# A change to a kernel

A Trainium2 kernel in Tile for eight cores. Each change is traced through the code before it is run; then its result is given, and at the end why.

## The inputs

From the reference program:

~~~python
kernel_name = 'mk_conv_preact_d2_conv_nchw64_e1c7c7'
def setup_float32(seed: int = 0):
    np.random.seed(seed)
    _w = jnp.asarray
    def _rec_inputs():
        import jax
        import jax.numpy as jnp
        _gk = jax.random.key(0)
        x = -0.0006537 + 1.001 * jax.random.normal(jax.random.fold_in(_gk, 1), (4, 64, 96, 96), jnp.float32)
        return x
    x = _rec_inputs()
    def _L0_conv_setup():
        import jax, jax.numpy as jnp
        import numpy as np
        key = jax.random.key(0)
        ks = jax.random.split(key, 10)
        B, C, H, W = (4, 64, 96, 96)
        C8 = C // 8
        R = C // 16
        s = 0.05
        return {'x': jax.random.normal(ks[0], (B, C, H, W), dtype=jnp.float32), 'wq': jax.random.normal(ks[1], (C8, C), dtype=jnp.float32) * s, 'bq': jnp.zeros((C8,), dtype=jnp.float32), 'wk': jax.random.normal(ks[2], (C8, C), dtype=jnp.float32) * s, 'bk': jnp.zeros((C8,), dtype=jnp.float32), 'wv': jax.random.normal(ks[3], (C, C), dtype=jnp.float32) * s, 'bv': jnp.zeros((C,), dtype=jnp.float32), 'ca_w1': jax.random.normal(ks[4], (R, C), dtype=jnp.float32) * s, 'ca_w2': jax.random.normal(ks[5], (C, R), dtype=jnp.float32) * s}
    _L0_conv_all = _L0_conv_setup()
    _L0_conv_in = {k: v for k, v in _L0_conv_all.items() if k in ('wq', 'bq', 'wk', 'bk', 'wv', 'bv', 'ca_w1', 'ca_w2', )}
    del _L0_conv_all
    def _L1_conv_setup():
        import jax, jax.numpy as jnp
        import numpy as np
        key = jax.random.key(0)
        ks = jax.random.split(key, 5)
        B, C_in, C_out, H, W, k = (16, 64, 64, 256, 256, 16)
        scale = 1.0 / (C_in * C_out)
        return {'u': jax.random.normal(ks[0], (B, C_in, H, W), dtype=jnp.float32), 'W_pos_re': scale * jax.random.normal(ks[1], (C_in, C_out, k, k), dtype=jnp.float32), 'W_pos_im': scale * jax.random.normal(ks[2], (C_in, C_out, k, k), dtype=jnp.float32), 'W_neg_re': scale * jax.random.normal(ks[3], (C_in, C_out, k, k), dtype=jnp.float32), 'W_neg_im': scale * jax.random.normal(ks[4], (C_in, C_out, k, k), dtype=jnp.float32)}
    _L1_conv_all = _L1_conv_setup()
    _L1_conv_in = {k: v for k, v in _L1_conv_all.items() if k in ('W_pos_re', 'W_pos_im', 'W_neg_re', 'W_neg_im', )}
    del _L1_conv_all
    return {
        "x": x,
        "L0_conv_wq": _L0_conv_in["wq"],
        "L0_conv_bq": _L0_conv_in["bq"],
        "L0_conv_wk": _L0_conv_in["wk"],
        "L0_conv_bk": _L0_conv_in["bk"],
        "L0_conv_wv": _L0_conv_in["wv"],
        "L0_conv_bv": _L0_conv_in["bv"],
        "L0_conv_ca_w1": _L0_conv_in["ca_w1"],
        "L0_conv_ca_w2": _L0_conv_in["ca_w2"],
        "L1_conv_W_pos_re": _L1_conv_in["W_pos_re"],
        "L1_conv_W_pos_im": _L1_conv_in["W_pos_im"],
        "L1_conv_W_neg_re": _L1_conv_in["W_neg_re"],
        "L1_conv_W_neg_im": _L1_conv_in["W_neg_im"],
    }
def setup_inputs():
    return {k: jnp.asarray(v).astype(jnp.bfloat16) for k, v in setup_float32(0).items()}
~~~

## The kernel

This version passes the check below. Lines that stand in the diff are not repeated here, as marked.

~~~python
import numpy as np
import ml_dtypes
import concourse.bass as bass
from concourse import mybir
from concourse.kernels.custom_comms import mesh
AF = mybir.ActivationFunctionType
OP = mybir.AluOpType
AX = mybir.AxisListType
ET = mybir.EngineType
BF = mybir.dt.bfloat16
F32 = mybir.dt.float32
I32 = mybir.dt.int32
G8 = [list(range(8))]
NPIX = 9216
ROWS = 1152
EPS = 1e-5
def input_shard_spec():
    ax = ("core_a", "core_b", "hbm")
    return {k: (None, None, ax, None) for k in ("L1_conv_W_pos_re", "L1_conv_W_pos_im", "L1_conv_W_neg_re", "L1_conv_W_neg_im")}
def _tables():
    m = np.arange(64)
    pn, khl, kw = m // 32, (m // 16) % 2, m % 16
    j = np.arange(8)
    kh = 2 * j[:, None] + khl[None, :] + 80 * pn[None, :]
    pos = np.arange(ROWS)
    F = np.zeros((8, 128, 9, 8, 2, 64), np.float32)
    G = np.zeros((8, 2, 32, 2, 8, ROWS), np.float32)
    cw = np.where(kw == 0, 1.0, 2.0) / 96.0
    for r in range(8):
        P = r * ROWS + pos
        h, w = P // 96, P % 96
        n = (kh[:, :, None] * h + kw[None, :, None] * w) % 96
        th = 2 * np.pi * n / 96.0
        c, s = np.cos(th), np.sin(th)
        F[r, :, :, :, 0, :] = (c / 96.0).transpose(2, 0, 1).reshape(9, 128, 8, 64).transpose(1, 0, 2, 3)
        F[r, :, :, :, 1, :] = (-s / 96.0).transpose(2, 0, 1).reshape(9, 128, 8, 64).transpose(1, 0, 2, 3)
        gc = (c * cw[None, :, None]).transpose(1, 0, 2).reshape(32, 2, 8, ROWS)
        gs = (-s * cw[None, :, None]).transpose(1, 0, 2).reshape(32, 2, 8, ROWS)
        G[r, :, :, 0] = gc.transpose(1, 0, 2, 3)
        G[r, :, :, 1] = gs.transpose(1, 0, 2, 3)
    F = F.reshape(8, 128, 9 * 1024).astype(ml_dtypes.bfloat16)
    G = G.reshape(8, 128, 8 * ROWS).astype(ml_dtypes.bfloat16)
    p = np.arange(128)
    gm = 0.25 * (((p[:, None] % 64) // 2) == ((p[None, :] % 64) // 2))
    fold = ((p[:, None] % 64) == (p[None, :] % 64)).astype(np.float32)
    cst = np.concatenate([gm, 0.5 * fold, fold / NPIX, fold], axis=1).astype(np.float32)
    cb = np.zeros((8, 128, 256), np.float32)
    cb[:, :, 0:128] = np.eye(128)
    cb[0, :, 128] = 96.0
    return F, G, cst, cb.astype(ml_dtypes.bfloat16)
class Kern:
    def __init__(self, tc, ins, outs, pools):
        self.tc, self.nc, self.ins, self.out = tc, tc.nc, ins, outs[0]
        self.cp, self.xp, self.kp, self.sp, self.smp, self.attp, self.ep, self.accp, self.sidep = pools
        self.final = False
    def side(self, dt=F32):
        n = 512 if dt == F32 else 1024
# ... lines 58 to 103 stand in the diff
        F, G, cst, cb = _tables()
        self.Fd = nc.inline_tensor(F, name="tabF")
# ... lines 106 to 137 stand in the diff
        nc.sync.dma_start(out=self.F[:].rearrange("p a b -> p (a b)"), in_=self.Fd[bass.ds(self.pid_sp, 1), :, :].squeeze(0))
        nc.sync.dma_start(out=self.G[:].rearrange("p a b -> p (a b)"), in_=self.Gd[bass.ds(self.pid_sp, 1), :, :].squeeze(0))
# ... lines 140 to 146 stand in the diff
        self.wv32 = cp.tile([128, 64], F32, name="wv32")
        self.w132 = cp.tile([128, 4], F32, name="w132")
        self.w232 = cp.tile([4, 128], F32, name="w232")
        for t in (self.wvbd, self.wk01, self.wqrep, self.wk32, self.wq32):
            nc.gpsimd.memset(t[:], 0.0)
    def setup_w(self):
        nc = self.nc
        ident = self.cb[:, 0:128]
        self.ident = ident
        ps = self.ep.tile([128, 3072], BF, name="e")
        nc.tensor.transpose(ps[0:65, 0:84], self.wn[0:84, 0:65], ident[0:84, 0:84])
        nc.tensor.transpose(ps[64:128, 1024 : 1024 + 84], self.wn[0:84, 0:64], ident[0:84, 0:84], tile_position=(0, 64))
# ... lines 159 to 176 stand in the diff
            xt, xo = self.x0
# ... lines 178 to 191 stand in the diff
        gs = self.small(4, "gs")
        nc.vector.tensor_copy(gs[:], ps[:, 0:4])
        r1 = self.inv_std(gs[:, 0:1], gs[:, 1:2], "n1")
# ... lines 195 to 221 stand in the diff
            else:
# ... lines 223 to 252 stand in the diff
            nc.vector.tensor_tensor(
                vT[:, 4 * e : 4 * e + 4].rearrange("p j h c -> p (j h) c"),
                p[:].rearrange("p (j c) -> p j c", c=64),
# ... lines 256 to 285 stand in the diff
        kT, qT = st["kT"], st["qT"]
# ... lines 287 to 308 stand in the diff
                nc.tensor.matmul(acc[64 * h : 64 * h + 64, :], lhsT=w, rhs=atts[h][:, 512 * g : 512 * g + 512], start=(i == 0 and g == 0), stop=(i == 23 and g == 2), tile_position=(0, 64 * h))
    def av_c(self, st, cc, att):
        nc, acc, vT = self.nc, st["acc"], st["vT"]
        for i4 in range(4):
            for g in range(3):
                kt = 24 * g + 4 * cc + i4
                w = vT[:, kt % 36, kt // 36, :]
                o = 512 * g + 128 * i4
                for h in range(2):
                    nc.tensor.matmul(acc[64 * h : 64 * h + 64, 0:64], lhsT=w, rhs=att[:, o + 64 * h : o + 64 * h + 64], start=(cc == 0 and i4 == 0 and g == 0), stop=(cc == 5 and i4 == 3 and g == 2), tile_position=(0, 64 * h))
    def evac(self, st, lo, n):
        nc = self.nc
        if lo == 0:
            st["o"] = self.sp.tile([128, 576], BF, name="o")
            st["sa"] = self.small(4, "sa")
            st["sc"] = self.small(4, "sc")
        s = st["sa"] if lo == 0 else st["sc"]
        nc.vector.scalar_tensor_tensor(st["o"][:, lo : lo + n], st["xo"][:, lo : lo + n], st["r1"], st["acc"][:, 0:n], OP.mult, OP.add, accum_out=s[:, 0:1])
    def stats(self, st, lo, n):
        nc = self.nc
# ... lines 329 to 337 stand in the diff
        ps = self.side(BF)
        if main:
            for i in range(4):
                nc.tensor.transpose(ps[:, 128 * i : 128 * i + 128], src[:, 128 * i : 128 * i + 128], id_)
        if tail:
            for h in range(2):
                p = slice(64 * h, 64 * h + 64)
                nc.tensor.transpose(ps[p, 512:576], src[p, 512:576], id_[p, p], tile_position=(64 * h, 64 * h))
        if main:
            nc.vector.tensor_copy(TT[:, 0:8, k, :].rearrange("p (h i) c -> p i h c", h=2), ps[:, 0:512].rearrange("p (i h c) -> p i h c", h=2, c=64))
        if tail:
            nc.vector.tensor_copy(TT[:, 8, k, :], ps[:, 512:576])
    def tail(self, b, st):
        nc, tc = self.nc, self.tc
        TT = self.sp.tile([128, 9, 2, 64], BF, name="TT")
# ... lines 353 to 381 stand in the diff
        yield ("wait", 4)
        rst = rec[:, :, 64:68]
        sg = self.small(4, "sg")
        nc.vector.tensor_reduce(sg[:, 0:3], rst[:, :, 0:3].rearrange("p r k -> p k r"), axis=AX.X, op=OP.add)
        nc.vector.tensor_reduce(sg[:, 3:4], rst[:, :, 3:4].rearrange("p r k -> p k r"), axis=AX.X, op=OP.max)
        ps = self.side()
# ... lines 388 to 428 stand in the diff
        nc.vector.tensor_mul(gd[0:64, :], s[0:64, :], r2[0:64, :])
        nc.vector.tensor_copy(gd[64:128, :], r2[64:128, :])
        D = self.sp.tile([128, 128], BF, name="D")
        nc.vector.tensor_scalar(D[:], self.cst[:, 384:512], gd[:], None, OP.mult)
        dcv = self.small(1, "dcv")
        nc.vector.tensor_sub(dcv[:], sb1[:], g2[:, 0:1])
# ... lines 435 to 441 stand in the diff
            nc.tensor.matmul(ps[:, 0:128], lhsT=D[:], rhs=recb[:, r, :], start=False, stop=(r == 7))
        U = self.sp.tile([128, 64, 2], BF, name="U")
# ... lines 444 to 459 stand in the diff
            nc.tensor.transpose(ps[p, 0:64], vm[p, :], self.ident[p, p], tile_position=(64 * h, 64 * h))
        vh = self.sp.tile([128, 64], BF, name="vh")
# ... lines 462 to 479 stand in the diff
                nc.tensor.matmul(ps[64 * h : 64 * h + 64, 0:64], lhsT=va[:, r, :], rhs=self.G[:, r, 1024 + 64 * h : 1088 + 64 * h], start=(r == 0), stop=(r == 7), tile_position=(0, 64 * h))
# ... lines 481 to 500 stand in the diff
            for v in g:
                if v == "mark":
                    return
        to_mark(preps[0])
        es = [self.echunk(sts[0], 0), self.echunk(sts[0], 1)]
        to_mark(preps[0])
# ... lines 507 to 550 stand in the diff
                    drain_p()
                if c + 2 < 54:
# ... lines 553 to 561 stand in the diff
                if c == 47:
                    self.evac(st, 0, 512)
                    st["acc"] = self.accp.tile([128, 512], F32, name="acc")
                    tq.append([self.tail(b, st), slot + 1])
                if c == 53:
# ... lines 567 to 573 stand in the diff
                pass
def kernel(tc, ins, outs):
    with (
        tc.sbuf_pool(name="cst", bufs=1) as cp,
        tc.sbuf_pool(name="xp", bufs=2) as xp,
        tc.sbuf_pool(name="kp", bufs=2) as kp,
        tc.sbuf_pool(name="sp", bufs=2) as sp,
        tc.sbuf_pool(name="smp", bufs=4) as smp,
        tc.sbuf_pool(name="attp", bufs=5) as attp,
        tc.psum_pool(name="ep", bufs=2) as ep,
        tc.psum_pool(name="accp", bufs=1) as accp,
        tc.psum_pool(name="sidep", bufs=1) as sidep,
    ):
        k = Kern(tc, ins, outs, (cp, xp, kp, sp, smp, attp, ep, accp, sidep))
        with tc.manual_schedule(engines={ET.PE, ET.Activation, ET.DVE, ET.SP}):
            k.run()
~~~

## The check

Each version is built for the chip and then run in the instruction-level simulator with its race detector on. The run must end, and the outputs must be finite and agree with the reference within bounds. A version can fail by a data race, a semaphore race, a deadlock, NaN or inf, wrong values, a read of memory that it has not written, or a refusal by the build. The simulator fills memory that was never written with NaN and refuses most reads of bytes that still belong to an earlier tile. Tile gives a tile its slot at its first write; tiles of one tag take their slots in the order in which the code first writes them, while other ready work may be reordered; a deadlock over slots is found when the kernel is built.

## Change 1, to the kernel above

~~~diff
--- before.py
+++ after.py
@@ -58,46 +58,43 @@
         return self.sidep.tile([128, n], dt, name="side")
     def small(self, n, name, dt=F32, bufs=None):
         return self.smp.tile([128, n], dt, name=name)
-    def rsqrt(self, v, tag):
+    def inv_std(self, gm, ge2, tag):
         nc = self.nc
+        nv = self.small(1, tag + "nv")
+        nc.vector.scalar_tensor_tensor(nv[:], gm, gm, ge2, OP.mult, OP.subtract)
+        n2 = self.small(1, tag + "n2")
+        nc.vector.tensor_scalar(n2[:], nv[:], 0.0, EPS, OP.min, OP.subtract)
         sh = self.small(1, tag + "sh", I32)
-        nc.vector.tensor_scalar(sh[:], v.bitcast(I32), 1, None, OP.logical_shift_right)
+        nc.vector.tensor_scalar(sh[:], n2[:].bitcast(I32), 1, None, OP.logical_shift_right)
         yi = self.small(1, tag + "yi", I32)
-        nc.vector.tensor_scalar(yi[:], sh[:], -1.0, float(0x5F3759DF), OP.mult, OP.add)
+        nc.vector.tensor_scalar(yi[:], sh[:], -1.0, float(0x5F3759DF + 0x40000000), OP.mult, OP.add)
         y = yi[:].bitcast(F32)
-        for k in range(3):
+        for k in range(2):
             a = self.small(1, f"{tag}a{k}")
-            nc.vector.scalar_tensor_tensor(a[:], y, v, y, OP.mult, OP.mult)
+            nc.vector.scalar_tensor_tensor(a[:], y, n2[:], y, OP.mult, OP.mult)
             b = self.small(1, f"{tag}b{k}")
-            nc.vector.tensor_scalar(b[:], a[:], -0.5, 1.5, OP.mult, OP.add)
+            nc.vector.tensor_scalar(b[:], a[:], 0.5, 1.5, OP.mult, OP.add)
             y2 = self.small(1, f"{tag}y{k}")
             nc.vector.tensor_mul(y2[:], y, b[:])
             y = y2[:]
         return y
-    def inv_std(self, gm, ge2, tag):
-        nc = self.nc
-        nv = self.small(1, tag + "nv")
-        nc.vector.scalar_tensor_tensor(nv[:], gm, gm, ge2, OP.mult, OP.subtract)
-        v = self.small(1, tag + "v")
-        nc.vector.tensor_scalar(v[:], nv[:], -1.0, 0.0, OP.mult, OP.max)
-        v2 = self.small(1, tag + "v2")
-        nc.vector.tensor_scalar(v2[:], v[:], EPS, None, OP.add)
-        return self.rsqrt(v2[:], tag)
     def load_x(self, b, first):
         nc = self.nc
         xv = self.ins["x"][b].rearrange("c h w -> c (h w)")
         xt = self.xp.tile([128, 4608], BF, name="xt")
         xo = self.smp.tile([128, 576], BF, name="xo")
-        oeng, pid = (nc.scalar, self.pid_act) if first else (nc.sync, self.pid_sp)
         np_ = 3 if first else 1
         w = 4608 // np_
+        xh = xv.rearrange("c (h j) -> h c j", h=2)
         for k in range(np_):
-            for h in range(2):
-                nc.sync.dma_start(out=xt[64 * h : 64 * h + 64, w * k : w * k + w], in_=xv[:, 4608 * h + w * k : 4608 * h + w * k + w])
-        for h in range(2):
-            oeng.dma_start(out=xo[64 * h : 64 * h + 64, 0:512], in_=xv[:, bass.ds(pid * ROWS + 512 * h, 512)])
-        for h in range(2):
-            oeng.dma_start(out=xo[64 * h : 64 * h + 64, 512:576], in_=xv[:, bass.ds(pid * ROWS + 1024 + 64 * h, 64)])
+            nc.sync.dma_start(out=xt[:, w * k : w * k + w], in_=xh[:, :, w * k : w * k + w])
+        if first:
+            self.pid_sp = nc.sync.partition_id()
+        pid = self.pid_sp
+        xa = xv[:, bass.ds(pid * ROWS, 1024)].rearrange("c (h j) -> h c j", h=2)
+        xc = xv[:, bass.ds(pid * ROWS + 1024, 128)].rearrange("c (h j) -> h c j", h=2)
+        nc.sync.dma_start(out=xo[:, 0:512], in_=xa)
+        nc.sync.dma_start(out=xo[:, 512:576], in_=xc)
         return xt, xo
     def setup_dma(self):
         nc, cp, ins = self.nc, self.cp, self.ins
@@ -106,32 +103,33 @@
         self.Gd = nc.inline_tensor(G, name="tabG")
         cstd = nc.inline_tensor(cst, name="tabC")
         cbd = nc.inline_tensor(cb, name="tabB")
-        self.pid_act = nc.scalar.partition_id()
+        self.cbd = cbd
         self.wn = cp.tile([128, 65], BF, name="wn")
         self.w2n = cp.tile([128, 4], BF, name="w2n")
         self.cst = cp.tile([128, 512], F32, name="cst")
         self.cb = cp.tile([128, 256], BF, name="cb")
-        nc.vector.memset(self.wn[:], 0.0)
-        nc.gpsimd.dma_start(out=self.cst[:], in_=cstd[:, :])
+        self.epst = cp.tile([128, 2], F32, name="epst")
+        nc.gpsimd.memset(self.wn[:], 0.0)
+        nc.gpsimd.memset(self.epst[:, 0:1], EPS)
         pre = "L0_conv_"
-        q = nc.scalar
-        q.dma_start(out=self.cb[:], in_=cbd[bass.ds(self.pid_act, 1), :, :].squeeze(0))
+        q, q2 = nc.scalar, nc.gpsimd
         q.dma_start(out=self.wn[0:64, 0:64], in_=ins[pre + "wv"][:, :])
         q.dma_start(out=self.wn[64:72, 0:64], in_=ins[pre + "wk"][:, :])
         q.dma_start(out=self.wn[72:80, 0:64], in_=ins[pre + "wq"][:, :])
-        q2 = nc.gpsimd
+        q.dma_start(out=self.cb[:, 0:128], in_=nc.inline_tensor(cb[0, :, 0:128], name="tabI")[:, :])
         q2.dma_start(out=self.wn[64:72, 64:65], in_=ins[pre + "bk"][:].unsqueeze(1))
         q2.dma_start(out=self.wn[72:80, 64:65], in_=ins[pre + "bq"][:].unsqueeze(1))
         q2.dma_start(out=self.wn[0:64, 64:65], in_=ins[pre + "bv"][:].unsqueeze(1))
         q2.dma_start(out=self.wn[80:84, 0:64], in_=ins[pre + "ca_w1"][:, :])
+        q2.dma_start(out=self.cst[:], in_=cstd[:, :])
         q2.dma_start(out=self.w2n[0:64, :], in_=ins[pre + "ca_w2"][:, :])
         q2.dma_start(out=self.w2n[64:128, :], in_=ins[pre + "ca_w2"][:, :])
     def late_dma(self):
         nc, cp, ins = self.nc, self.cp, self.ins
-        self.pid_sp = nc.sync.partition_id()
         self.F = cp.tile([128, 9, 1024], BF, name="F")
         self.G = cp.tile([128, 8, ROWS], BF, name="G")
         self.wm = cp.tile([128, 2, 64, 32], BF, name="wm")
+        nc.sync.dma_start(out=self.cb[:, 128:256], in_=self.cbd[bass.ds(self.pid_sp, 1), :, 128:256].squeeze(0))
         for pn, s in enumerate(("pos", "neg")):
             for ri, t in enumerate(("re", "im")):
                 nc.sync.dma_start(out=self.wm[64 * ri : 64 * ri + 64, pn], in_=ins[f"L1_conv_W_{s}_{t}"][:, :, :, :].rearrange("i o h w -> i o (h w)"))
@@ -140,7 +138,7 @@
     def setup_mem(self):
         nc, cp = self.nc, self.cp
         self.wvbd = cp.tile([128, 128], BF, name="wvbd")
-        self.wk01 = cp.tile([128, 16], BF, name="wk01")
+        self.wk01 = cp.tile([128, 64], BF, name="wk01")
         self.wqrep = cp.tile([128, 256], BF, name="wqrep")
         self.wk32 = cp.tile([128, 128], F32, name="wk32")
         self.wq32 = cp.tile([128, 128], F32, name="wq32")
@@ -159,18 +157,21 @@
         nc.tensor.transpose(ps[0:4, 2048 : 2048 + 128], self.w2n[:, 0:4], ident)
         c = nc.vector.tensor_copy
         lo, hi = ps[0:65, 0:84], ps[64:128, 1024 : 1024 + 84]
-        for g in range(3):
-            c(self.wqrep[0:64, 32 * g : 32 * g + 8], lo[0:64, 72:80])
-            c(self.wqrep[64:128, 128 + 32 * g : 128 + 32 * g + 8], hi[:, 72:80])
-            c(self.wk32[0:65, 32 * g : 32 * g + 8], lo[:, 64:72])
-            c(self.wq32[0:65, 32 * g : 32 * g + 8], lo[:, 72:80])
+        def rep3(out, src, n):
+            c(out.rearrange("p (g o) -> p g o", g=n)[:, :, 0:8], src.unsqueeze(1).to_broadcast([src.shape[0], n, 8]))
+        rep3(self.wqrep[0:64, 0:96], lo[0:64, 72:80], 3)
+        rep3(self.wqrep[64:128, 128:224], hi[:, 72:80], 3)
         c(self.wk01[0:64, 0:8], lo[0:64, 64:72])
-        c(self.wk01[64:128, 8:16], hi[:, 64:72])
+        c(self.wk01[64:128, 32:40], hi[:, 64:72])
+        rep3(self.wk32[0:65, 0:96], lo[:, 64:72], 3)
+        rep3(self.wq32[0:65, 0:96], lo[:, 72:80], 3)
+        yield
         c(self.wvbd[0:64, 0:64], lo[0:64, 0:64])
         c(self.wvbd[64:128, 64:128], hi[:, 0:64])
         c(self.wv32[0:65, :], lo[:, 0:64])
         c(self.w132[0:64, :], lo[0:64, 80:84])
         c(self.w232[:], ps[0:4, 2048 : 2048 + 128])
+        yield
     def prep(self, b, st, first):
         nc = self.nc
         if first:
@@ -178,14 +179,31 @@
         else:
             xt, xo = self.load_x(b, False)
         st["xo"] = xo
-        bst = self.sp.tile([128, 9, 6], F32, name="bst")
-        for k in range(9):
-            nc.vector.bn_stats(bst[:, k, :], xt[:, 512 * k : 512 * k + 512])
-            if not first and k % 3 == 2:
-                yield 0
         mv = self.small(2, "mv")
+        if first:
+            bst = self.sp.tile([128, 6, 6], F32, name="bst")
+            asq = self.small(2, "asq")
+            sink = self.sp.tile([128, 1536], BF, name="sink", bufs=1)
+            sw = self.setup_w()
+            nc.scalar.activation(self.epst[:, 1:2], self.epst[:, 0:1], AF.Sigmoid)
+            for k in range(3):
+                nc.vector.bn_stats(bst[:, k, :], xt[:, 512 * k : 512 * k + 512])
+            xm = xt[:, 1536:3072]
+            nc.scalar.activation(sink[:], xm, AF.Copy, scale=1.0 / 4608, accum_out=asq[:, 0:1])
+            nc.scalar.activation(sink[:], xm, AF.Square, scale=4608**-0.5, accum_out=asq[:, 1:2])
+            next(sw)
+            for k in range(3):
+                nc.vector.bn_stats(bst[:, 3 + k, :], xt[:, 3072 + 512 * k : 3584 + 512 * k])
+        else:
+            bst = self.sp.tile([128, 9, 6], F32, name="bst")
+            for k in range(9):
+                nc.vector.bn_stats(bst[:, k, :], xt[:, 512 * k : 512 * k + 512])
+                yield (0, 610)
         nc.vector.bn_aggr(mv[:], bst[:].rearrange("p a b -> p (a b)"))
         nc.vector.scalar_tensor_tensor(mv[:, 1:2], mv[:, 0:1], mv[:, 0:1], mv[:, 1:2], OP.mult, OP.add)
+        if first:
+            nc.vector.scalar_tensor_tensor(mv[:], mv[:], 2.0 / 3, asq[:], OP.mult, OP.add)
+        yield (0, 500, 1)
         ps = self.side()
         nc.tensor.matmul(ps[:, 0:2], lhsT=self.cst[:, 0:128], rhs=mv[:], start=True, stop=True)
         nc.tensor.matmul(ps[:, 2:4], lhsT=self.cst[:, 128:256], rhs=mv[:], start=True, stop=True)
@@ -195,27 +213,28 @@
         b1 = self.small(1, "b1")
         nc.vector.scalar_tensor_tensor(b1[:], gs[:, 0:1], -1.0, r1, OP.mult, OP.mult)
         st["r1"], st["b1"], st["gs"] = r1, b1, gs
-        yield 200
+        yield (100, 2200, 2)
         bx = self.small(1, "bx")
+        wq = self.kp.tile([128, 256], BF, name="wq")
+        nc.vector.tensor_scalar(wq[:], self.wqrep[:], r1, None, OP.mult)
+        wk = self.kp.tile([128, 64], BF, name="wk")
+        nc.vector.tensor_scalar(wk[:], self.wk01[:], r1, None, OP.mult)
         nc.vector.memset(bx[64:65, :], 1.0)
         nc.vector.tensor_copy(bx[0:64, :], b1[0:64, :])
-        wq = self.kp.tile([128, 256], BF, name="wq")
-        nc.vector.tensor_scalar(wq[:], self.wqrep[:], r1, None, OP.mult)
-        wk = self.kp.tile([128, 16], BF, name="wk")
-        nc.vector.tensor_scalar(wk[:], self.wk01[:], r1, None, OP.mult)
-        ps = self.side()
-        nc.tensor.matmul(ps[:, 0:1], lhsT=self.wk32[0:65, :], rhs=bx[0:65, :], start=True, stop=True)
-        nc.tensor.matmul(ps[:, 1:2], lhsT=self.wq32[0:65, :], rhs=bx[0:65, :], start=True, stop=True)
+        yield (0, 400, 1)
         kq = self.small(2, "kqb")
-        nc.vector.tensor_copy(kq[:], ps[:, 0:2])
-        yield 200
         qT = self.kp.tile([128, ROWS], BF, name="qT")
-        kT = self.kp.tile([128, 3072], BF, name="kT")
+        kT = self.kp.tile([96, 3072], BF, name="kT")
         vT = self.kp.tile([128, 36, 2, 64], BF, name="vT")
         st["qT"], st["kT"], st["vT"] = qT, kT, vT
         vst = {}
-        def qpiece(k, use_e=False):
-            p = self.ep.tile([128, 1536], F32, name="e") if use_e else self.side()
+        def biases():
+            ps = self.side()
+            nc.tensor.matmul(ps[:, 0:1], lhsT=self.wk32[0:65, :], rhs=bx[0:65, :], start=True, stop=True)
+            nc.tensor.matmul(ps[:, 1:2], lhsT=self.wq32[0:65, :], rhs=bx[0:65, :], start=True, stop=True)
+            nc.vector.tensor_copy(kq[:], ps[:, 0:2])
+        def qpiece(k, p=None):
+            p = self.side() if p is None else p
             if k < 2:
                 nc.tensor.matmul(p[:, 0:512], lhsT=wq[:, 128 * k : 128 * k + 128], rhs=xo[:, 0:512], start=True, stop=True)
                 o, i = qT[:, 512 * k : 512 * k + 512], p[:, 0:512]
@@ -223,30 +242,35 @@
                 for h in range(2):
                     nc.tensor.matmul(p[:, 64 * h : 64 * h + 64], lhsT=wq[:, 128 * h : 128 * h + 128], rhs=xo[:, 512:576], start=True, stop=True)
                 o, i = qT[:, 1024:1152], p[:, 0:128]
-            if use_e:
-                nc.scalar.activation(o, i, AF.Identity, bias=kq[:, 1:2])
-            else:
-                nc.vector.tensor_scalar(o, i, kq[:, 1:2], None, OP.add)
-        def kpiece(i):
-            p = self.side()
+            yield
+            nc.vector.tensor_scalar(o, i, kq[:, 1:2], None, OP.add)
+            yield
+        def kpiece(i, p=None):
+            p = self.side() if p is None else p
             for g in range(3):
                 pos = 3072 * g + 512 * i
                 h, c0 = pos // 4608, pos % 4608
-                nc.tensor.matmul(p[32 * g : 32 * g + 8, 0:512], lhsT=wk[:, 8 * h : 8 * h + 8], rhs=xt[:, c0 : c0 + 512], start=True, stop=True, tile_position=(0, 32 * g))
-            for g in range(3):
-                nc.vector.tensor_scalar(kT[32 * g : 32 * g + 8, 512 * i : 512 * i + 512], p[32 * g : 32 * g + 8, :], kq[32 * g : 32 * g + 8, 0:1], None, OP.add)
-        def vpiece(e):
-            if not vst:
-                wv = self.kp.tile([128, 128], BF, name="wv")
-                nc.vector.tensor_scalar(wv[:], self.wvbd[:], r1, None, OP.mult)
-                bxb = self.kp.tile([128, 128], F32, name="bxb")
-                nc.vector.tensor_copy(bxb[0:65, :], bx[0:65, :].to_broadcast([65, 128]))
-                p = self.side()
-                nc.tensor.matmul(p[:, 0:64], lhsT=bxb[0:65, :], rhs=self.wv32[0:65, :], start=True, stop=True)
-                vb = self.kp.tile([128, 64], F32, name="vb")
-                nc.vector.tensor_copy(vb[:], p[:, 0:64])
-                vst["wv"], vst["vb"] = wv, vb
+                nc.tensor.matmul(p[32 * g : 32 * g + 32, 0:512], lhsT=wk[:, 32 * h : 32 * h + 32], rhs=xt[:, c0 : c0 + 512], start=True, stop=True, tile_position=(0, 32 * g))
+            yield
+            nc.vector.tensor_scalar(kT[:, 512 * i : 512 * i + 512], p[0:96, 0:512], kq[0:96, 0:1], None, OP.add)
+            yield
+        def both(g):
+            next(g)
+            next(g)
+        def vbias():
+            wv = self.kp.tile([128, 128], BF, name="wv")
+            nc.vector.tensor_scalar(wv[:], self.wvbd[:], r1, None, OP.mult)
+            bxb = self.kp.tile([128, 128], F32, name="bxb")
+            nc.vector.tensor_copy(bxb[0:65, :], bx[0:65, :].to_broadcast([65, 128]))
+            yield
             p = self.side()
+            nc.tensor.matmul(p[:, 0:64], lhsT=bxb[0:65, :], rhs=self.wv32[0:65, :], start=True, stop=True)
+            vb = self.kp.tile([128, 64], F32, name="vb")
+            nc.vector.tensor_copy(vb[:], p[:, 0:64])
+            vst["wv"], vst["vb"] = wv, vb
+            yield
+        def vpiece(e, p=None):
+            p = self.side() if p is None else p
             for k in range(4):
                 jj = 4 * e + k
                 nc.tensor.matmul(p[:, 128 * k : 128 * k + 128], lhsT=xt[:, 128 * jj : 128 * jj + 128], rhs=vst["wv"][:], start=True, stop=True)
@@ -256,30 +280,49 @@
                 vst["vb"][:].unsqueeze(1).to_broadcast([128, 8, 64]),
                 OP.add,
             )
-        qpiece(0, first)
-        yield 280
-        kpiece(0)
-        yield 280
-        qpiece(1, first)
-        yield 280
         if first:
+            eb = self.ep.tile([128, 1536], F32, name="e")
+            q0, k0, q1 = qpiece(0, eb[:, 0:512]), kpiece(0, eb[:, 512:1024]), qpiece(1, eb[:, 1024:1536])
+            next(q0)
+            next(k0)
+            biases()
+            next(q1)
+            nc.scalar.activation(kT[:, 0:512], eb[0:96, 512:1024], AF.Identity, bias=kq[0:96, 0:1])
+            next(q0)
+            next(q1)
             yield "mark"
-        for e in (0, 6, 3):
+            next(sw)
+            both(vbias())
+            vpiece(0)
+            vpiece(6, self.accp.tile([128, 512], F32, name="acc"))
+            vpiece(3)
+            yield "mark"
+        else:
+            biases()
+            vb = vbias()
+            next(vb)
+            yield (150, 450, 1)
+            next(vb)
+            yield (150, 200, 1)
+            for g in (qpiece(0), kpiece(0), qpiece(1)):
+                both(g)
+                yield (270, 600, 1)
+        V = (290, 670, 1)
+        K = (290, 600, 1)
+        for e in () if first else (0, 6, 3):
             vpiece(e)
-            yield 330
-        if first:
-            yield "mark"
+            yield V
         for i, es in ((1, (1, 7, 4)), (2, (2, 8, 5))):
-            kpiece(i)
-            yield 280
+            both(kpiece(i))
+            yield K
             for e in es:
                 vpiece(e)
-                yield 330
+                yield V
         for i in (3, 4, 5):
-            kpiece(i)
-            yield 280
-        qpiece(2)
-        yield 130
+            both(kpiece(i))
+            yield K
+        both(qpiece(2))
+        yield (130, 200, 1)
     def echunk(self, st, c):
         nc = self.nc
         e = self.ep.tile([128, 1536], F32, name="e")
@@ -287,22 +330,22 @@
         if c < 48:
             i, blk = c // 2, c % 2
             for g in range(3):
-                r = slice(32 * g, 32 * g + 8)
+                r = slice(32 * g, 32 * g + 32)
                 nc.tensor.matmul(e[:, 512 * g : 512 * g + 512], lhsT=kT[r, 128 * i : 128 * i + 128], rhs=qT[r, 512 * blk : 512 * blk + 512], start=True, stop=True, tile_position=(32 * g, 0))
         else:
             for i4 in range(4):
                 i = 4 * (c - 48) + i4
                 for g in range(3):
-                    r = slice(32 * g, 32 * g + 8)
+                    r = slice(32 * g, 32 * g + 32)
                     nc.tensor.matmul(e[:, 512 * g + 128 * i4 : 512 * g + 128 * i4 + 128], lhsT=kT[r, 128 * i : 128 * i + 128], rhs=qT[r, 1024:1152], start=True, stop=True, tile_position=(32 * g, 0))
         return e
     def act(self, e):
         att = self.attp.tile([128, 1536], BF, name="att")
         self.nc.scalar.activation(att[:], e[:], AF.Sigmoid)
         return att
-    def av_pair(self, st, i, atts):
+    def av_pair(self, st, i, atts, gs):
         nc, acc, vT = self.nc, st["acc"], st["vT"]
-        for g in range(3):
+        for g in gs:
             kt = 24 * g + i
             w = vT[:, kt % 36, kt // 36, :]
             for h in range(2):
@@ -329,9 +372,13 @@
         s = st["sa"] if lo == 0 else st["sc"]
         o, x = st["o"][:, lo : lo + n], st["xo"][:, lo : lo + n]
         j = self.sp.tile([128, 512], BF, name="junk")
+        cost = (0, 100 + n)
         nc.vector.scalar_tensor_tensor(j[:, 0:n], o, 1.0, o, OP.mult, OP.mult, accum_out=s[:, 1:2])
+        yield cost
         nc.vector.scalar_tensor_tensor(j[:, 0:n], o, 1.0, x, OP.mult, OP.mult, accum_out=s[:, 2:3])
+        yield cost
         nc.vector.reduce_max(s[:, 3:4], o, axis=AX.X)
+        yield cost
     def trans(self, st, src, k, main, tail):
         nc, id_ = self.nc, self.ident
         TT = st["TT"]
@@ -353,29 +400,31 @@
         st["TT"] = TT
         o, xo, r1, b1, gs = st["o"], st["xo"], st["r1"], st["b1"], st["gs"]
         self.trans(st, xo, 1, True, True)
-        yield 500
-        self.stats(st, 0, 512)
+        yield (350, 400, 1)
         self.trans(st, o, 0, True, False)
-        yield 400
+        yield (300, 300, 1)
+        yield from self.stats(st, 0, 512)
         while "cdone" not in st:
             yield "idle"
-        self.stats(st, 512, 64)
         self.trans(st, o, 0, False, True)
+        yield (100, 150, 1)
+        for _ in self.stats(st, 512, 64):
+            pass
         pay = self.sp.tile([128, 8, 68], F32, name="pay")
         payb = pay[:, :, 0:64].bitcast(BF)
         s4 = self.small(4, "s4")
         nc.vector.tensor_add(s4[:, 0:3], st["sa"][:, 0:3], st["sc"][:, 0:3])
         nc.vector.tensor_max(s4[:, 3:4], st["sa"][:, 3:4], st["sc"][:, 3:4])
         nc.vector.tensor_copy(pay[:, :, 64:68], s4[:].unsqueeze(1).to_broadcast([128, 8, 4]))
-        yield 100
+        yield (0, 900)
         for q in range(2):
             ps = self.side()
             for t in range(9):
                 nc.tensor.matmul(ps[:], lhsT=TT[:, t].rearrange("p k c -> p (k c)"), rhs=self.F[:, t, 512 * q : 512 * q + 512], start=(t == 0), stop=(t == 8))
                 if t % 2 == 1:
-                    yield 530
+                    yield (530, 0, int(t == 1))
             nc.vector.tensor_copy(payb[:, 4 * q : 4 * q + 4, :], ps[:].rearrange("p (j k) -> p j k", k=128))
-            yield 270
+            yield (270, 600, 1)
         rec = self.sp.tile([128, 8, 68], F32, name="rec")
         recb = rec[:, :, 0:64].bitcast(BF)
         mesh.tile_mesh_alltoall_device(tc, rec[:], pay[:], replica_groups=G8)
@@ -388,41 +437,46 @@
         nc.tensor.matmul(ps[:, 0:3], lhsT=self.cst[:, 256:384], rhs=sg[:, 0:3], start=True, stop=True)
         m3 = self.small(3, "m3")
         nc.vector.tensor_copy(m3[:], ps[:, 0:3])
+        yield (60, 800, 1)
         am = self.small(2, "am")
         nc.vector.tensor_copy(am[0:64, 1:2], sg[64:128, 3:4])
         nc.vector.tensor_max(am[0:64, 1:2], am[0:64, 1:2], sg[0:64, 3:4])
         nc.vector.tensor_copy(am[0:64, 0:1], m3[0:64, 0:1])
         nc.vector.tensor_scalar(am[0:64, :], am[0:64, :], b1[0:64, :], None, OP.add)
-        yield 100
+        yield (0, 900)
         ps = self.side()
         nc.tensor.matmul(ps[0:4, 0:2], lhsT=self.w132[0:64, :], rhs=am[0:64, :], start=True, stop=True)
         hr = self.sp.tile([4, 2], F32, name="hr")
         hs = self.sp.tile([4, 1], F32, name="hs")
         nc.vector.tensor_scalar(hr[:], ps[0:4, 0:2], 0.0, None, OP.max)
         nc.vector.tensor_add(hs[:], hr[:, 0:1], hr[:, 1:2])
+        yield (60, 500, 1)
         mo = self.small(3, "mo")
         nc.vector.tensor_add(mo[:, 0:1], m3[:, 0:1], b1[:])
         t1 = self.small(1, "t1")
         nc.vector.tensor_add(t1[:], mo[:, 0:1], m3[:, 0:1])
         nc.vector.scalar_tensor_tensor(mo[:, 1:2], t1[:], b1[:], m3[:, 1:2], OP.mult, OP.add)
         nc.vector.scalar_tensor_tensor(mo[:, 2:3], gs[:, 2:3], b1[:], m3[:, 2:3], OP.mult, OP.add)
-        yield 100
+        yield (0, 500)
         ps = self.side()
         nc.tensor.matmul(ps[:, 0:1], lhsT=self.w232[:], rhs=hs[:], start=True, stop=True)
         s = self.small(1, "s")
         nc.scalar.activation(s[:], ps[:, 0:1], AF.Sigmoid)
+        yield (60, 0, 1)
+        yield ("wait", 1)
         me = self.small(2, "me")
         nc.vector.scalar_tensor_tensor(me[:, 0:1], mo[:, 0:1], s[:], gs[:, 2:3], OP.mult, OP.add)
         t2 = self.small(1, "t2")
         nc.vector.scalar_tensor_tensor(t2[:], mo[:, 1:2], s[:], mo[:, 2:3], OP.mult, OP.add)
         nc.vector.tensor_add(t2[:], t2[:], mo[:, 2:3])
         nc.vector.scalar_tensor_tensor(me[:, 1:2], t2[:], s[:], gs[:, 3:4], OP.mult, OP.add)
-        yield 100
+        yield (0, 800)
         ps = self.side()
         nc.tensor.matmul(ps[:, 0:2], lhsT=self.cst[:, 0:128], rhs=me[:], start=True, stop=True)
         g2 = self.small(2, "g2")
         nc.vector.tensor_copy(g2[:], ps[:, 0:2])
         r2 = self.inv_std(g2[:, 0:1], g2[:, 1:2], "n2")
+        yield (60, 2200, 1)
         sb1 = self.small(1, "sb1")
         nc.vector.tensor_mul(sb1[:], s[:], b1[:])
         gd = self.small(1, "gd")
@@ -435,7 +489,7 @@
         nc.vector.tensor_mul(dcv[:], dcv[:], r2)
         Dd = self.sp.tile([64, 128], BF, name="Dd")
         nc.vector.tensor_scalar(Dd[:], self.cst[0:64, 384:512], dcv[0:64, :], None, OP.mult)
-        yield 100
+        yield (0, 1000)
         ps = self.side()
         nc.tensor.matmul(ps[:, 0:128], lhsT=Dd[:], rhs=self.cb[0:64, 128:256], start=True, stop=False)
         for r in range(8):
@@ -444,16 +498,16 @@
         nc.vector.tensor_copy(U[0:64].rearrange("p m k -> p k m"), ps[0:64, 0:128].rearrange("p (k m) -> p k m", m=64))
         nc.vector.tensor_scalar(U[64:128, :, 0], ps[64:128, 64:128], -1.0, None, OP.mult)
         nc.vector.tensor_copy(U[64:128, :, 1], ps[64:128, 0:64])
-        yield 600
+        yield (600, 600, 1)
         ps = self.side()
         for m in range(64):
             m2, par = m // 2, m % 2
             nc.tensor.matmul(ps[64 * par : 64 * par + 64, 2 * m2 : 2 * m2 + 2], lhsT=self.wm[:, m // 32, :, m % 32], rhs=U[:, m, :], start=True, stop=True, tile_position=(0, 64 * par))
             if m % 14 == 13:
-                yield 520
+                yield (500, 0, int(m == 13))
         vm = self.sp.tile([128, 64], BF, name="vm")
         nc.vector.tensor_copy(vm[:], ps[:, 0:64])
-        yield 200
+        yield (250, 200, 1)
         ps = self.side(BF)
         for h in range(2):
             p = slice(64 * h, 64 * h + 64)
@@ -462,18 +516,20 @@
         nc.vector.tensor_copy(vh[:], ps[:, 0:64])
         va = self.sp.tile([128, 8, 64], BF, name="va")
         mesh.tile_mesh_allgather_device(tc, va[:], vh[:], "R P F -> S P R F", replica_groups=G8)
+        yield (80, 200, 1)
         base = self.sp.tile([128, 576], F32, name="base")
         nc.vector.scalar_tensor_tensor(base[:], o[:], s[:], xo[:], OP.mult, OP.add)
-        yield ("wait", 4)
+        yield (0, 700)
+        yield ("wait", 3)
         fin = self.sp.tile([128, 576], BF, name="fin")
         ps = self.side()
         for r in range(8):
             for h in range(2):
                 nc.tensor.matmul(ps[64 * h : 64 * h + 64, :], lhsT=va[:, r, :], rhs=self.G[:, r, 512 * h : 512 * h + 512], start=(r == 0), stop=(r == 7), tile_position=(0, 64 * h))
             if r % 2 == 1 and r < 7:
-                yield 530
+                yield (530, 0, int(r == 1))
         nc.vector.scalar_tensor_tensor(fin[:, 0:512], base[:, 0:512], sb1[:], ps[:], OP.add, OP.add)
-        yield 530
+        yield (530, 620, 1)
         ps = self.side()
         for r in range(8):
             for h in range(2):
@@ -481,20 +537,19 @@
         nc.vector.scalar_tensor_tensor(fin[:, 512:576], base[:, 512:576], sb1[:], ps[:, 0:64], OP.add, OP.add)
         fa = self.sp.tile([128, 8, 576], BF, name="fa")
         mesh.tile_mesh_allgather_device(tc, fa[:], fin[:], "R P F -> S P R F", replica_groups=G8)
-        yield 530
-        yield ("wait", 5)
+        yield (500, 150, 1)
+        yield ("wait", 6)
         ov = self.out[b].rearrange("c h w -> c (h w)").rearrange("c (r j) -> c r j", r=8)
         q2 = nc.scalar if self.final else nc.sync
         for h in range(2):
             nc.sync.dma_start(out=ov[:, :, 512 * h : 512 * h + 512], in_=fa[64 * h : 64 * h + 64, :, 0:512])
             q2.dma_start(out=ov[:, :, 1024 + 64 * h : 1088 + 64 * h], in_=fa[64 * h : 64 * h + 64, :, 512:576])
-        yield 0
+        yield (0, 0)
     def run(self):
         self.setup_mem()
         self.setup_dma()
         self.x0 = self.load_x(0, True)
         self.late_dma()
-        self.setup_w()
         sts = [dict() for _ in range(4)]
         preps = [self.prep(b, sts[b], b == 0) for b in range(4)]
         def to_mark(g):
@@ -507,44 +562,48 @@
         pq = [preps[0]]
         tq = []
         slot = 0
+        bank = [0, 0]
         def drain_p():
             while pq:
                 for _ in pq[0]:
                     pass
                 pq.pop(0)
-        def side_work(budget):
-            while budget > 0:
-                done = False
+        def side_work():
+            bank[0] = min(bank[0] + 580, 900)
+            bank[1] = min(bank[1] + 1200, 1300)
+            allocs = 0
+            while bank[0] > 0 and bank[1] > 0 and allocs < 1:
+                v = None
                 for ent in list(tq):
-                    if ent[1] > slot:
-                        continue
-                    v = next(ent[0], "end")
-                    if v == "end":
-                        tq.remove(ent)
-                    elif isinstance(v, tuple):
-                        ent[1] = slot + v[1]
-                    elif v == "idle":
-                        ent[1] = slot + 1
-                        continue
-                    else:
-                        budget -= max(v, 60)
-                    done = True
-                    break
-                if done:
-                    continue
-                if not pq:
+                    while ent[1] <= slot and v is None:
+                        v = next(ent[0], "end")
+                        if v == "end":
+                            tq.remove(ent)
+                            ent[1] = 1 << 30
+                            v = None
+                        elif v == "idle":
+                            ent[1] = slot + 1
+                            v = None
+                        elif v[0] == "wait":
+                            ent[1] = slot + v[1]
+                            v = None
+                    if v is not None:
+                        break
+                while v is None and pq:
+                    v = next(pq[0], None)
+                    if v is None:
+                        pq.pop(0)
+                if v is None:
                     return
-                v = next(pq[0], "end")
-                if v == "end":
-                    pq.pop(0)
-                else:
-                    budget -= max(v, 60)
+                bank[0] -= v[0]
+                bank[1] -= v[1]
+                allocs += v[2] if len(v) > 2 else 0
         for b in range(4):
             st = sts[b]
             if b < 3:
                 pq.append(preps[b + 1])
             st["acc"] = self.accp.tile([128, 512], F32, name="acc")
-            prev = None
+            prev = pend = None
             for c in range(54):
                 att = self.act(es.pop(0))
                 if c == 52 and b < 3:
@@ -553,9 +612,15 @@
                     es.append(self.echunk(st, c + 2))
                 elif b < 3:
                     es.append(self.echunk(sts[b + 1], c + 2 - 54))
+                if pend:
+                    self.av_pair(*pend)
+                    pend = None
                 if c < 48:
-                    if c % 2:
-                        self.av_pair(st, c // 2, (prev, att))
+                    if c == 47:
+                        self.av_pair(st, 23, (prev, att), (0, 1, 2))
+                    elif c % 2:
+                        self.av_pair(st, c // 2, (prev, att), (0, 1))
+                        pend = (st, c // 2, (prev, att), (2,))
                     prev = att
                 else:
                     self.av_c(st, c - 48, att)
@@ -567,7 +632,7 @@
                     self.evac(st, 512, 64)
                     st["cdone"] = True
                 slot += 1
-                side_work(520)
+                side_work()
         self.final = True
         for ent in tq:
             for _ in ent[0]:
~~~

### Trace

1. Hunks in order.
   - `inv_std` absorbs `rsqrt`: negated variance `n2`, constant plus 0x40000000, two Newton trips.
   - `load_x`: merged 128-partition DMAs, all on SP, with `pid_sp` created here.
   - `setup_dma`/`late_dma`: `cb` loaded in two halves, `epst` added, `wn` cleared on Pool.
   - `wk01` goes from 16 to 64 columns. `setup_w` becomes a generator with `rep3`.
   - `prep`: ACT takes a third of the statistics (`asq`, `sink`), `eb` holds three pieces, `acc` is borrowed, `kT` is [96, 3072], yields are tuples.
   - `echunk`: contraction over 32 rows. `av_pair` takes `gs`.
   - `stats` is a generator. `tail` gets new yields and waits. `side_work` uses two banks and one alloc per slot; `pend` is added.

2. Does the inverse square root still hold? `nv` = mean² − E[x²], and min 0 then minus EPS gives n2 = −(v+eps). Its bits are 0x80000000 plus those of v+eps. Shifted right by one, `sh` = 0x40000000 + bits/2. The Trainium skill's page on DVE scalar operands and raw-bit mode says logical shifts are exact on the 32-bit lane, so the sign bit moves down as a one. For v = 1, sh = 0x5FC00000, and 0x9F3759DF − that = 0x3F7759DF, about 0.966. fp32 rounding near 2^31 costs a few hundred units in the bit pattern, which is negligible. Then a = −v·y² and b = 0.5a + 1.5, the right sign. Two trips bring a 3.4% guess to about 5e-6, far inside bf16.

3. Do the merged loads carry the same bytes? `xh` is [2, 64, 4608] with h outermost; the destination is 128 rows in order 64h + c. Row 64h + c gets channel c, pixels 4608h on, as before. `xa` starts at pid·1152, halves of 512; `xc` at pid·1152+1024, halves of 64: the old offsets. The shapes are 3-D against 2-D with equal counts (128·1536). Whether the builder accepts that is not printed. The SBUF side steps partitions only through dim 0.

4. Is `pid_sp` set before use? `load_x(0, True)` sets it before `pid = self.pid_sp`, and `late_dma` follows. `pid_act` has no remaining use. `cb[:, 0:128]` comes from `tabI`, the same identity for every rank; columns 128:256 come by rank. The first reader of the second half is the tail. Every byte is written.

5. Padded weights. `setup_mem` clears all of `wk01`; columns 0:8 and 32:40 are filled, so `wk[:, 32h:32h+32]` is 8 real columns and 24 zeros. The product fills p[32g:32g+32], so p[0:96] is fully written before the 96-row read. `kq` is zero on padding rows because `wk32` has zeros there. `rep3` on 0:96 with n=3 writes 32g to 32g+8; 128:224 is also 96 wide. `qT` is written on 128 rows with zero padding. The 32-row contraction in `echunk` reads only written bytes and adds zeros. Row tiles g use different banks (512·g fp32).

6. Statistics of batch 0. Six groups of 512 cover 0:1536 and 3072:4608. `mv` becomes mean and E[x²] of 3072 values; times 2/3 gives sums over 4608. ACT adds sum(x)/4608 and sum(x²)/4608 for the middle 1536. The totals match. `asq` is written in both columns before it is read. `bst` shares a tag at two sizes, which takes the maximum.

7. Can the "e" slots lock? There are two slots of three banks. `ps` of `setup_w` takes one, `eb` the other. Before the first mark, `eb` is read by DVE and ACT, so `echunk` 0 gets its slot. `echunk` 1 needs the slot of `ps`, whose last readers are traced later by `next(sw)`. Those copies are DVE instructions right behind the `q1` add, and none needs `echunk` 1. PE waits, DVE copies, `ps` is released, and PE continues to `vbias`. No cycle. The borrowed `acc` is released after the add of `vpiece(6)`, before `st["acc"]` is written.

8. Does anything allocate the single `side` slot while another generator holds it half filled? Tail yields inside F, wm and G loops hold it. Prep pieces run through `both`, and `vbias` yields before its `side()`, so prep never holds it across a yield. While a tail is mid-loop its entry is ready and is chosen first. Remaining danger: `drain_p` at c = 52, or two tails at once.

9. Trip count of a tail. At c = 47 it runs the xo transpose; at 48 o's; at 49 statistics; then idle till `cdone`. At 53 comes the tail transpose. In the next batch, slot 0 does the payload and starts F; at about 530 per step and 580 income, F ends near slot 7. Wait 4 leads to 12. Scalar steps run to about 19, the wm loop to about 23, the gather and wait 3 to about 28, G to about 34, wait 6 to about 40. That ends before 47, so two tails do not overlap. At c = 52 the new tail is idle with no side tile open, so the drain is harmless.

10. Are pieces traced before their readers? Batch 0 makes one alloc per slot: kpiece 1 at slot 0, V 1, 7, 4 at slots 1 to 3, kpiece 2 at slot 4, V 2, 8, 5 by 7, kpieces 3 to 5 by 10, qpiece 2 at 11. `echunk` 8 is issued in trip 6; `av_pair` i = 4 in trip 9; `echunk` 48 in trip 46. All come later. Other batches drain at 52 before `echunk(sts[b+1], 0)`.

11. `pend`. c = 1 issues g 0 and 1; trip 2 issues g 2. c = 45's remainder runs in trip 46; c = 47 issues all three, then `evac`. The start is on i 0, g 0 and the stop on i 23, g 2, in order. Live `att` tiles are three of five.

12. Space grows by about 3 KiB for `sink` and little else, while `kT` keeps its bytes per partition. A rough total near 185 KiB stays below 208.

13. Weighing. No certain fault is met. The riskiest access is the write of `echunk` 1 into the slot of the setup `ps`; it closes by `c(self.w232[:], ...)` and its neighbours on DVE, which depend on no later PE work. Residual doubt lies in the builder's acceptance of 3-D against 2-D DMA shapes and in the shift of a negative int32. A pass is forecast.

Verdict before the run: it passes the check (chance of passing: 79 in 100).

### Result

The version passed the check.

## Why change 1 passed

A near version read memory that it had not written, or went out of bounds:

~~~text
concourse.bass_interp.WorkerFailure: Worker process crashed during simulation: 1 (exit code 1), 2 (exit code 1), 3 (exit code 1), 4 (exit code 1), 5 (exit code 1), 6 (exit code 1), 7 (exit code 1), 8 (exit code 1)
Worker 1 raised RuntimeError: Attempt to read data for sbuf tensor vT_236 (id: 46) accessed memory that's uninitialized
(The other workers' errors are in this exception's `raised`, and on stderr.)
~~~

From that version to this one:

~~~diff
--- before.py
+++ after.py
@@ -270,6 +270,6 @@
             vst["wv"], vst["vb"] = wv, vb
             yield
-        def vpiece(e):
-            p = self.side()
+        def vpiece(e, p=None):
+            p = self.side() if p is None else p
             for k in range(4):
                 jj = 4 * e + k
@@ -294,4 +294,7 @@
             next(sw)
             both(vbias())
+            vpiece(0)
+            vpiece(6, self.accp.tile([128, 512], F32, name="acc"))
+            vpiece(3)
             yield "mark"
         else:
@@ -307,5 +310,5 @@
         V = (290, 670, 1)
         K = (290, 600, 1)
-        for e in (0, 6, 3):
+        for e in () if first else (0, 6, 3):
             vpiece(e)
             yield V
~~~

The easiest place to break is the tracing order between the first V pieces of batch 0 and the first `av_pair`. `vpiece(e)` writes `vT[:, 4 * e : 4 * e + 4]`. At c = 1, `av_pair` runs with i = 0 and (0, 1), so it reads kt = 0 and 24, pieces 0 and 6. At c = 2 `pend` reads kt = 48, index 12, piece 3.

The new `side_work` stops after one allocation (`allocs < 1`) and runs at the end of each trip. Before c = 1's reads it has run only once.

In the near version, batch 0 left pieces 0, 6 and 3 to the loop `for e in (0, 6, 3)` after the mark, so that one call traced only `vpiece(0)`. Piece 6 was missing when kt = 24 was read. The message names tensor `vT_236` as uninitialized; it does not name the instruction, but in the order of the code the read of kt = 24 is the first read of a piece not yet traced.

The version here calls `vpiece(0)`, `vpiece(6, ...)` and `vpiece(3)` before the second `yield "mark"`, which `to_mark(preps[0])` reaches before the chunk loop. The starting kernel was protected in the same way: its loop over (0, 6, 3) stood before that mark. The rule comes from the code's tracing order and the check's ban on unwritten reads.

The trace in hindsight. The forecast was right, but the closest risk was passed over. Step 10 decided most: it set pieces 1, 7 and 4 against the i = 4 reads, yet never set pieces 0, 6 and 3 against i = 0 in trips 1 and 2. Step 7 mentions `vpiece(6)` only for the release of `acc`.

Step 13 misjudges the risk in "The riskiest access is the write of `echunk` 1": the near version's run puts the exposed access at `vT`, closed by the three calls before the second mark.

The result settles the open doubts about 3-D against 2-D DMA shapes and the shift of negative int32 bits, as far as build and simulator go; no run on a chip is shown. The space total in step 12 was an estimate.

To carry over. When side work is limited to fewer pieces per trip, or pieces move across a mark, check each consumer's first trip against the pieces traced by then, here indices kt = 0, 24 and 48 of `vT`, not only later ones.
